# A change to a kernel

A Trainium2 kernel in Tile. Each change is traced through the code before it is run; then its result is given, and at the end why.

## The inputs

The reference program's inputs, by name, type and shape:

~~~text
L0_attn_x: float32 [2, 2048, 256]
L0_attn_means: float32 [8, 256]
L0_attn_prompt_weight: float32 [16, 256]
L0_attn_x_proj_weight: float32 [64, 256]
L0_attn_dt_projs_weight: float32 [256, 32]
L0_attn_dt_projs_bias: float32 [256]
L0_attn_A_logs: float32 [256, 16]
L0_attn_Ds: float32 [256]
L0_ffn_w_gate: float32 [256, 8]
L0_ffn_w1: float32 [8, 256, 512]
L0_ffn_w3: float32 [8, 256, 512]
L0_ffn_w2: float32 [8, 512, 256]
~~~

## The kernel

This version passes the check below. Parts that the changes do not touch are left out, as marked.

~~~python
from contextlib import ExitStack
import concourse.bass as bass
import concourse.tile as tile
from concourse import mybir
from concourse._compat import with_exitstack
from concourse.ap import dram_disjoint_views
from concourse.masks import make_identity, make_upper_triangular
F32 = mybir.dt.float32
BF16 = mybir.dt.bfloat16
I32 = mybir.dt.int32
AF = mybir.ActivationFunctionType
ALU = mybir.AluOpType
AX = mybir.AxisListType
PSUM = bass.MemoryType.PSUM
DRAM = bass.MemoryType.DRAM
P = 128
CH = 512
LN_EPS = 1e-5
NORM_EPS_SQ = 1e-24
LOWEST = -3.0e38
@with_exitstack
def scan_moe_kernel(
    ctx: ExitStack,
    tc: tile.TileContext,
    x: bass.AP,
    choosers: bass.AP,
    prompt_wT: bass.AP,
    x_proj_wT: bass.AP,
    dt_wT: bass.AP,
    dt_bias: bass.AP,
    a_logs: bass.AP,
    ds_: bass.AP,
    w_up: bass.AP,
    w_down: bass.AP,
    out: bass.AP,
):
    nc = tc.nc
    B, L, D = x.shape
    E = w_up.shape[0]
    K = choosers.shape[2] - E
    NS = prompt_wT.shape[1]
    R = dt_wT.shape[0]
    H = w_down.shape[2] * P // D
    J = L // P
    ND = D // P
    NH = H // P
    NCH = L // CH
    JC = CH // P
    XP = R + 2 * NS
    TS = P
    NT = (2 * B * L - E) // TS + E
    SH = 4
    MID = (E + 1) / 2
    HC = CH // 2
    BJ = B * J
    assert K == E == 8 and R == 32 and L % CH == 0 and H == CH
    NQ = 4
    Q = NS // NQ
    G = P // Q
    assert Q * G == P and G == 32
    cst = ctx.enter_context(tc.tile_pool(name="cst", bufs=1))
    lst = ctx.enter_context(tc.tile_pool(name="lst", bufs=4))
    pre = ctx.enter_context(tc.tile_pool(name="pre", bufs=4))
    prep = ctx.enter_context(tc.tile_pool(name="prep", bufs=2))
    scn = ctx.enter_context(tc.tile_pool(name="scn", bufs=2))
    ffn = ctx.enter_context(tc.tile_pool(name="ffn", bufs=2))
    ps_s = ctx.enter_context(tc.tile_pool(name="ps_s", bufs=1, space=PSUM))
    ps_t = ctx.enter_context(tc.tile_pool(name="ps_t", bufs=2, space=PSUM))
    ps_h = ctx.enter_context(tc.tile_pool(name="ps_h", bufs=1, space=PSUM))
    ps_m = ctx.enter_context(tc.tile_pool(name="ps_m", bufs=2, space=PSUM))
    front = ctx.enter_context(ExitStack())
    tok = front.enter_context(tc.tile_pool(name="tok", bufs=8))
    sml = front.enter_context(tc.tile_pool(name="sml", bufs=1))
    dram = ctx.enter_context(tc.tile_pool(name="dram", bufs=1, space=DRAM))
    w_row = cst.tile([P, NT], I32, name="w_row")
    line_of = [cst.tile([P, J], I32, name=f"line_of{b}") for b in range(B)]
    token_of = cst.tile([P, NT], I32, name="token_of")
    first = [cst.tile([K, NCH], F32, name=f"first{b}") for b in range(B)]
    ROWS = B * L + TS
    xn_d = dram.tile([ROWS, D + SH], F32, name="xn")
    out_rows = out.rearrange("b l d -> (b l) d")
    bc_d = [
        [dram.tile([2 * NS, CH], F32, name=f"bc{b}_{c}") for c in range(NCH)] for b in range(B)
    ]
    traced = nc.cur_bb.bb.instructions
    start_of_order = len(traced)
    def keep_order(instructions):
        order = {}
        for ins in instructions:
            if ins.engine in order:
                tc.add_manual_dep(ins, order[ins.engine].name, behind, reason="in the order of the text")
            order[ins.engine] = ins
    KE = K + E
    chosen_by = cst.tile([P, ND, KE], F32, name="chosen_by")
# ... lines 95 to 97 left out
    def load_x(b: int, j0: int, pool=tok):
        xt = pool.tile([P, JC, D + SH], F32, tag="tok", name="xt")
        nc.sync.dma_start(xt[:, :, 0:D], x_rows[b][:, j0 : j0 + JC, :])
        return xt
    xts = [load_x(b, j0) for b in range(B) for j0 in range(0, J, JC)]
    ident = cst.tile([P, P], F32, name="ident")
    make_identity(nc, ident)
    for xt in xts:
        nc.gpsimd.memset(xt[:, :, D:], 0.0)
    before = cst.tile([P, P], F32, name="before")
    make_upper_triangular(nc, before, val=1.0, diag=False)
    ones = cst.tile([P, P], F32, name="ones")
    nc.vector.memset(ones, 1.0)
    mask = cst.tile([P, G], F32, name="mask")
    nc.vector.tensor_reduce(mask, ident.rearrange("p (t n) -> p t n", n=Q), AX.X, ALU.add)
    idx_l = sml.tile([P, BJ, K], F32, name="idx_l")
    nc.gpsimd.iota(
        idx_l, pattern=[[0, BJ], [1, K]], base=-K, channel_multiplier=0,
        allow_small_or_imprecise_dtypes=True,
    )
    BK = B * K
    idx_m = sml.tile([P, BK, J], F32, name="idx_m")
    nc.gpsimd.iota(
        idx_m.rearrange("p (b k) j -> p b k j", b=B), pattern=[[0, B], [1, K], [0, J]], base=-K,
        channel_multiplier=0, allow_small_or_imprecise_dtypes=True,
    )
    keep = sml.tile([P, BK, J], F32, name="keep")
    nc.vector.memset(keep, 1.0)
    nc.vector.memset(keep[:, :, 0:1], 0.0)
    keep2 = sml.tile([P, E, BJ], F32, name="keep2")
    nc.vector.memset(keep2, 1.0)
    nc.vector.memset(keep2[:, :, 0:1], 0.0)
    idx_t = cst.tile([P, NT], F32, name="idx_t")
    nc.gpsimd.iota(
        idx_t, pattern=[[1, NT]], base=0, channel_multiplier=0,
        allow_small_or_imprecise_dtypes=True,
    )
    LC = 8
    idx_p = cst.tile([P, P, LC], BF16, name="idx_p")
    nc.gpsimd.iota(
        idx_p, pattern=[[1, P], [0, LC]], base=0, channel_multiplier=0,
        allow_small_or_imprecise_dtypes=True,
    )
    part_p = cst.tile([P, B], F32, name="part_p")
    nc.gpsimd.iota(
        part_p, pattern=[[P, B]], base=0, channel_multiplier=1, allow_small_or_imprecise_dtypes=True
    )
    part_j = cst.tile([P, J], BF16, name="part_j")
    nc.gpsimd.iota(
        part_j, pattern=[[1, J]], base=1, channel_multiplier=0, allow_small_or_imprecise_dtypes=True
    )
    spare = cst.tile([P, 1], F32, name="spare")
    nc.gpsimd.iota(
        spare, pattern=[[0, 1]], base=B * L + 1, channel_multiplier=1,
        allow_small_or_imprecise_dtypes=True,
    )
    zero = cst.tile([P, D + SH], F32, name="zero")
    nc.vector.memset(zero, 0.0)
    te8 = cst.tile([P, NT], F32, name="te8")
    n_used = cst.tile([P, 1], I32, name="n_used")
    row_p = cst.tile([P, 1], F32, name="row_p")
    nc.gpsimd.iota(
        row_p, pattern=[[0, 1]], base=0, channel_multiplier=1, allow_small_or_imprecise_dtypes=True
    )
    NW = 3
    w13_sb = [cst.tile([P, 2 * ND * H], F32, name=f"w13_{i}") for i in range(NW - 1)]
    w2_sb = [cst.tile([P, NH * D], F32, name=f"w2_{i}") for i in range(NW - 1)]
    at = cst.tile([K, CH], F32, name="at")
    nc.gpsimd.iota(
        at, pattern=[[1, CH]], base=0, channel_multiplier=0, allow_small_or_imprecise_dtypes=True
    )
    begins = cst.tile([K, NCH], F32, name="begins")
    nc.gpsimd.iota(
        begins, pattern=[[-CH, NCH]], base=0, channel_multiplier=0,
        allow_small_or_imprecise_dtypes=True,
    )
    pwT = cst.tile([P, ND, NS], F32, name="pwT")
    nc.sync.dma_start(pwT, prompt_wT.rearrange("(h p) s -> p h s", p=P))
    xpT = cst.tile([P, ND, XP], F32, name="xpT")
    nc.sync.dma_start(xpT, x_proj_wT.rearrange("(h p) c -> p h c", p=P))
    dtT = cst.tile([XP + R, D], F32, name="dtT")
    for t in range(2):
        nc.sync.dma_start(dtT[t * XP : t * XP + R, :], dt_wT)
    bias = cst.tile([P, ND], F32, name="bias")
    nc.sync.dma_start(bias, dt_bias)
    drow = cst.tile([P, D], F32, name="drow")
    nc.sync.dma_start(drow, ds_.partition_broadcast(P))
    na = cst.tile([P, ND, NS], F32, name="na")
    nc.sync.dma_start(na, a_logs)
    nc.sync.dma_start(xn_d[B * L :, :], zero)
    def rsqrt(r, v, shape):
        guess = sml.tile(shape, I32, tag="rs_g", name="rs_g")
        nc.vector.tensor_scalar(guess, v[:].bitcast(I32), 1, None, ALU.logical_shift_right)
        nc.vector.tensor_scalar(
            r[:].bitcast(I32), guess, -1.0, float(0x5F3759DF), ALU.mult, ALU.add
        )
        t = sml.tile(shape, F32, tag="rs_t", name="rs_t")
        for _ in range(3):
            nc.vector.scalar_tensor_tensor(t, v, -0.5, r, ALU.mult, ALU.mult)
            nc.vector.tensor_mul(t, t, r)
            nc.vector.scalar_tensor_tensor(r, t, 1.5, r, ALU.add, ALU.mult)
    sq = sml.tile([P, ND, K], F32, tag="sq_m", name="sq_m")
    nc.vector.tensor_mul(sq, chosen_by[:, :, 0:K], chosen_by[:, :, 0:K])
    pk = ps_m.tile([P, KE + K], F32, tag="m", name="pk")
# ... lines 202 to 205 left out
    chooser = cst.tile([P, ND, G], F32, name="chooser")
    nc.vector.memset(chooser, 0.0)
    nc.vector.scalar_tensor_tensor(
        chooser[:, :, 0:KE], pk[:, 0:KE].unsqueeze(1).to_broadcast([P, ND, KE]), -1.0 / D, chosen_by, ALU.mult,
        ALU.add,
    )
    m_len = sml.tile([P, K], F32, tag="m_len", name="m_len")
    nc.vector.tensor_scalar_max(m_len, pk[:, KE:], NORM_EPS_SQ)
    m_scale = sml.tile([P, K], F32, tag="m_scale", name="m_scale")
    rsqrt(m_scale, m_len, [P, K])
    def small_weights():
        cp = cst.tile([K, XP], F32, name="cp")
        nc.vector.memset(cp, 0.0)
        differ = cst.tile([P, ND, K], F32, name="differ")
        nc.vector.tensor_copy(differ[:, :, 0:1], chosen_by[:, :, 0:1])
        nc.vector.tensor_sub(differ[:, :, 1:], chosen_by[:, :, 1:K], chosen_by[:, :, 0 : K - 1])
        pc = ps_m.tile([K, NS], F32, tag="m", name="pc")
# ... lines 223 to 228 left out
        nc.vector.tensor_scalar_mul(na, na, -1.0)
        return cp
    def over(v, last_dim):
        return v.unsqueeze(2).to_broadcast([P, v.shape[1], last_dim])
    def first_of_max(v, m, i):
        n = v.shape[1]
        nc.vector.tensor_reduce(m, v, AX.X, ALU.max)
        c = sml.tile([P, n, K], F32, tag="fm_c", name="fm_c", bufs=2)
        nc.vector.tensor_tensor(c, v, over(m, K), ALU.is_equal)
        nc.vector.tensor_mul(c, c, idx_l[:, 0:n, :])
        nc.vector.tensor_reduce(i, c, AX.X, ALU.min)
    def list_tokens(place, of_batch, width: int, tag: str, factors, between=()):
        n = place.shape[1]
        lo_hi = []
        for what, op, by in (("lo", ALU.bitwise_and, P - 1), ("hi", ALU.logical_shift_right, 7)):
            v = lst.tile([P, n], I32, tag=f"{tag}i", name="v", bufs=1)
            nc.vector.tensor_scalar(v, place, by, None, op)
            f = lst.tile([P, n], BF16, tag=f"{tag}{what}", name="f", bufs=1)
            nc.vector.tensor_copy(f, v)
            lo_hi.append(f)
        lo, hi = lo_hi
        pl = ps_m.tile([P, 2, width], F32, tag="m", name="pl")
        for m in range(n // LC):
            own = slice(m * LC, (m + 1) * LC)
            one, num = factors(width)
            nc.vector.tensor_tensor(
                one, idx_p, lo[:, own].unsqueeze(1).to_broadcast([P, P, LC]), ALU.is_equal
            )
            nc.vector.tensor_tensor(
                num[:, 2], idx_p[:, 0:width, :], hi[:, own].unsqueeze(1).to_broadcast([P, width, LC]),
                ALU.is_equal,
            )
            b = of_batch[m]
            j0 = m * LC % J
            nc.scalar.activation(num[:, 0], num[:, 2], AF.Copy, scale=part_p[:, b : b + 1])
            nc.vector.tensor_mul(
                num[:, 1], num[:, 2],
                part_j[:, j0 : j0 + LC].unsqueeze(1).to_broadcast([P, width, LC]),
            )
            for i in range(LC):
                nc.tensor.matmul(
                    pl, lhsT=one[:, :, i], rhs=num[:, 0:2, :, i],
                    start=m == 0 and i == 0, stop=m == n // LC - 1 and i == LC - 1,
                )
            if m < len(between):
                between[m]()
        by_p = lst.tile([P, width], F32, tag=f"{tag}h", name="by_p", bufs=1)
        nc.vector.tensor_scalar_mul(by_p, pl[:, 0, :], float(J))
        tokens = lst.tile([P, width], F32, tag=f"{tag}t", name="tokens", bufs=1)
        nc.vector.tensor_add(tokens, by_p, pl[:, 1, :])
        return tokens
    def front_factors(width: int):
        one = tok.tile([P, P, LC], BF16, tag="tok", name="one")
        num = tok.tile([P, 3, width, LC], BF16, tag="tok", name="num")
        return one, num
    def late_factors(width: int):
        one = lst.tile([P, P, LC], BF16, tag="one", name="one", bufs=1)
        num = lst.tile([P, 3, width, LC], BF16, tag="num", name="num", bufs=1)
        return one, num
    by_chooser = [ps_h.tile([P, CH], F32, tag=f"h{b}", name="by_chooser") for b in range(B)]
    scores = [ps_s.tile([P, JC, JC, G], F32, tag=f"y{b}", name="scores") for b in range(B)]
    st = sml.tile([P, BJ, 6], F32, tag="st", name="st")
    xTs = {}
    def take_stats(k: int):
        for i in range(JC):
            nc.vector.bn_stats(st[:, k * JC + i, :], xts[k][:, i, 0:D])
    def turn_rows(k: int):
        xTs[k] = prep.tile([P, ND, CH], F32, tag="du" if k % 2 else "dl", name="xT")
        for h in range(ND):
            pool, tag = ((ps_m, "m"), (ps_t, "t"))[h]
            pt = pool.tile([P, JC, P], F32, tag=tag, name="pt_x")
            for i in range(JC):
                nc.tensor.transpose(pt[:, i, :], xts[k][:, i, h * P : (h + 1) * P], ident)
            nc.scalar.copy(xTs[k][:, h, :], pt.rearrange("p i t -> p (i t)"))
    def score(ks):
        for h in range(ND):
            for k in ks:
                b, r0 = k * JC // J, k % (J // JC) * G
                nc.tensor.matmul(
                    by_chooser[b][r0 : r0 + G, :], lhsT=chooser[:, h, :], rhs=xTs[k][:, h, :],
                    start=h == 0, stop=h == ND - 1,
                )
    def turn_scores(b: int):
        scT = scn.tile([P, CH], F32, tag="ht", name="scT", bufs=4)
        nc.scalar.copy(scT, by_chooser[b])
        for i in range(JC):
            nc.tensor.transpose(scores[b][:, :, i, :], scT[:, i * P : (i + 1) * P], ident)
    def of_batch(b: int):
        return scores[b].rearrange("p a i c -> p (a i) c")
    def find_norm():
        nm = sml.tile([P, BJ], F32, tag="nm", name="nm")
        nc.vector.tensor_add(nm, st[:, :, 1], st[:, :, 4])
        nc.vector.tensor_scalar_mul(nm, nm, -0.5)
        df = sml.tile([P, BJ], F32, tag="df", name="df")
        nc.vector.tensor_sub(df, st[:, :, 1], st[:, :, 4])
        nc.vector.tensor_mul(df, df, df)
        ve = sml.tile([P, BJ], F32, tag="ve", name="ve")
# ... lines 326 to 328 left out
        rstd = sml.tile([P, BJ], F32, tag="rstd", name="rstd")
        rsqrt(rstd, ve, [P, BJ])
        nr = sml.tile([P, BJ], F32, tag="nr", name="nr")
        nc.vector.tensor_mul(nr, nm, rstd)
        return nm, rstd, nr
    def normalize(k: int, on_act: bool):
        for i in range(JC):
            j = k * JC + i
            row = xts[k][:, i, 0:D]
            if on_act:
                nc.scalar.activation(
# ... lines 340 to 346 left out
        nc.sync.dma_start(
            xn_d[b * L : (b + 1) * L, :].rearrange("(p j) d -> p j d", j=J)[:, j0 : j0 + JC, :],
            xts[k],
        )
    def count_members():
        sc = sml.tile([P, BJ, K], F32, tag="sc", name="sc")
        for b in range(B):
            nc.vector.tensor_tensor(
                sc[:, b * J : (b + 1) * J, :], of_batch(b)[:, :, 0:K],
                m_scale.unsqueeze(1).to_broadcast([P, J, K]), ALU.mult,
            )
        bm = sml.tile([P, BJ], F32, tag="bm", name="bm")
        bk = sml.tile([P, BJ], F32, tag="bk", name="bk")
        first_of_max(sc, bm, bk)
        oh = sml.tile([P, BK, J], F32, tag="both", name="oh")
        nc.vector.tensor_tensor(
            oh.rearrange("p (b k) j -> p b k j", b=B), idx_m.rearrange("p (b k) j -> p b k j", b=B),
            bk.rearrange("p (b j) -> p b j", b=B).unsqueeze(2).to_broadcast([P, B, K, J]),
            ALU.is_equal,
        )
        cum = sml.tile([P, BK, J], F32, tag="cum2", name="cum")
# ... lines 368 to 371 left out
        tot = sml.tile([P, BK], F32, tag="tot", name="tot")
        nc.vector.tensor_copy(tot, cum[:, :, J - 1])
        return oh, cum, tot
    def sort_tokens(oh, cum, tot):
        pn = ps_m.tile([P, 2 * BK + B], F32, tag="m", name="pn")
# ... lines 377 to 383 left out
        cnt = sml.tile([P, BK], F32, tag="cnt", name="cnt")
        nc.vector.tensor_copy(cnt, pn[:, BK : 2 * BK])
        base = sml.tile([P, BK], F32, tag="base", name="base")
        for b in range(B):
            own = slice(b * K, (b + 1) * K)
            nc.vector.tensor_tensor_scan(
                base[:, own], ones[:, 0:K], cnt[:, own], 0.0, ALU.mult, ALU.add
            )
        nc.vector.tensor_sub(base, base, cnt)
        nc.vector.scalar_tensor_tensor(base, base, -1.0, pn[:, 0:BK], ALU.add, ALU.add)
        cntT = sml.tile([K, B], F32, tag="cntT", name="cntT")
        nc.vector.tensor_copy(cntT, pn[0:K, 2 * BK : 2 * BK + B])
        po = ps_m.tile([K, B], F32, tag="m", name="po")
        nc.tensor.matmul(po, lhsT=before[0:K, 0:K], rhs=cntT, start=True, stop=True)
        fst = sml.tile([K, B], F32, tag="fst", name="fst")
        nc.vector.tensor_copy(fst, po)
        nc.vector.tensor_tensor(cum, cum, over(base, J), ALU.add)
        nc.vector.tensor_mul(cum, cum, oh)
        posf = sml.tile([P, BJ], F32, tag="posf", name="posf")
# ... lines 403 to 406 left out
        pos = cst.tile([P, BJ], I32, name="pos")
        nc.vector.tensor_copy(pos, posf)
        for b in range(B):
            nc.vector.tensor_scalar(first[b], begins, fst[:, b : b + 1], None, ALU.add)
        return pos
    def list_rows(b: int, pos):
        own = slice(b * J, (b + 1) * J)
        tokens = list_tokens(
            pos[:, own], [b] * (J // LC), J, "s", late_factors
        )
        nc.vector.tensor_scalar(line_of[b], tokens, -1.0, None, ALU.add)
    lg = sml.tile([P, BJ, E], F32, tag="lg", name="lg")
    oh_e = sml.tile([P, 2, BJ, E], F32, tag="oh", name="oh_e")
    best = [sml.tile([P, BJ], F32, tag=f"best{i}", name="best") for i in range(2)]
    which = [sml.tile([P, BJ], F32, tag=f"which{i}", name="which") for i in range(2)]
    both = sml.tile([P, E, BJ], F32, tag="both", name="both")
# ... lines 423 to 440 left out
    def route():
# ... lines 442 to 444 left out
        cum = sml.tile([P, E, BJ], F32, tag="cum2", name="cum2")
# ... lines 446 to 449 left out
        tot = sml.tile([P, E], F32, tag="tot2", name="tot2")
        nc.vector.tensor_copy(tot, cum[:, :, BJ - 1])
        pn = ps_m.tile([P, 2 * E], F32, tag="m", name="pn2")
# ... lines 453 to 455 left out
        n_i = sml.tile([P, E], I32, tag="n_i", name="n_i")
# ... lines 457 to 460 left out
        nt = sml.tile([P, E], F32, tag="nt", name="nt")
        nc.vector.tensor_copy(nt, n_i)
        end = sml.tile([P, E], F32, tag="end", name="end")
        nc.vector.tensor_tensor_scan(end, ones[:, 0:E], nt, 0.0, ALU.mult, ALU.add)
        base = sml.tile([P, E], F32, tag="base2", name="base2")
# ... lines 466 to 469 left out
        at = sml.tile([P, 2, BJ, E], F32, tag="at", name="at_slot")
        for i in range(2):
            nc.vector.tensor_mul(at[:, i], oh[:, i], cum.rearrange("p e j -> p j e"))
        sf = sml.tile([P, 2, BJ], F32, tag="sf", name="sf")
        nc.vector.tensor_reduce(sf, at, AX.X, ALU.add)
        slot = sml.tile([P, 2 * BJ], I32, tag="slot", name="slot")
        nc.vector.tensor_copy(slot, sf.rearrange("p i j -> p (i j)"))
        def find_weights():
            ge = sml.tile([P, NT, E], F32, tag="ge", name="ge")
# ... lines 479 to 481 left out
            te = sml.tile([P, NT], F32, tag="te", name="te")
# ... lines 483 to 486 left out
            held = sml.tile([P, NT], F32, tag="held", name="held")
# ... lines 488 to 494 left out
        def find_shares():
            share = sml.tile([P, BJ, SH], F32, tag="share", name="share")
# ... lines 497 to 518 left out
        none = sml.tile([P, NT], F32, tag="none", name="none")
        nc.vector.tensor_scalar(none, tokens, 0.0, spare, ALU.is_equal, ALU.mult)
        nc.vector.scalar_tensor_tensor(token_of, tokens, -1.0, none, ALU.add, ALU.add)
    def gather_scan(b: int, c: int):
        xs = pre.tile([P, JC, D + SH], F32, tag="tok", name="xs")
        for i in range(JC):
            q = c * JC + i
            nc.gpsimd.indirect_dma_start(
                out=xs[:, i, :], out_offset=None, in_=xn_d,
                in_offset=bass.IndirectOffsetOnAxis(ap=line_of[b][:, q : q + 1], axis=0),
            )
        return xs
    class Piece:
        def __init__(self, b: int, c: int):
            self.b, self.c = b, c
            self.zs, self.ys, self.bts = [None] * NQ, [None] * ND, [None] * NQ
        def gather(self):
            self.xs = gather_scan(self.b, self.c)
        def turn(self, h: int):
            if h == 0:
                self.u = pre.tile([P, ND, CH], F32, tag="tok", name="u")
            pt = ps_m.tile([P, JC, P], F32, tag="m", name="pt_u")
            for i in range(JC):
                nc.tensor.transpose(pt[:, i, :], self.xs[:, i, h * P : (h + 1) * P], ident)
            nc.scalar.copy(self.u[:, h, :], pt.rearrange("p i t -> p (i t)"))
        def find_members(self):
            b, c = self.b, self.c
            self.member = scn.tile([K, CH], F32, tag="member", name="member", bufs=1)
            nc.vector.tensor_scalar(self.member, at, first[b][:, c : c + 1], None, ALU.is_ge)
        def project(self, h: int):
            if h == 0:
                self.px = ps_m.tile([2 * XP, HC], F32, tag="m", name="px")
            for t in range(2):
                nc.tensor.matmul(
                    self.px[t * XP : (t + 1) * XP, :], lhsT=xpT[:, h, :],
                    rhs=self.u[:, h, t * HC : (t + 1) * HC], start=h == 0, stop=False,
                )
        def end_projection(self):
            for t in range(2):
                nc.tensor.matmul(
                    self.px[t * XP : (t + 1) * XP, :], lhsT=cp,
                    rhs=self.member[:, t * HC : (t + 1) * HC], start=False, stop=True,
                )
            self.xd = prep.tile([2 * XP, HC], F32, tag="xd", name="xd")
# ... lines 563 to 568 left out
        def load_z(self, q: int):
            z = scn.tile([P, CH // G, G], F32, tag=f"z{q}", name="z", bufs=1)
            rows = bc_d[self.b][self.c][NS + q * Q : NS + (q + 1) * Q, :]
            nc.sync.dma_start(
                z.rearrange("p a t -> p (a t)"),
                rows.unsqueeze(0).to_broadcast([G, Q, CH]),
            )
            self.zs[q] = z
        def mask_z(self, q: int):
            z = self.zs[q]
            nc.vector.tensor_mul(z, z, mask.unsqueeze(1).to_broadcast([P, CH // G, G]))
        def load_b(self, q: int, parts: int = 1):
            bt = scn.tile([P, Q, CH], F32, tag="b", name="bt")
            n = Q // parts
            for i in range(0, Q, n):
                nc.sync.dma_start(
                    bt[:, i : i + n, :],
                    bc_d[self.b][self.c][q * Q + i : q * Q + i + n, :].partition_broadcast(P),
                )
            self.bts[q] = bt
        def size_products(self):
            self.pd = [ps_m.tile([P, ND, HC], F32, tag="m", name="pd") for _ in range(2)]
            for h in range(ND):
                for t in range(2):
                    nc.tensor.matmul(
                        self.pd[t][:, h, :], lhsT=dtT[t * XP : t * XP + R, h * P : (h + 1) * P],
                        rhs=self.xd[t * XP : t * XP + R, :], start=True, stop=True,
                    )
        def size(self):
            self.size_products()
            self.step_size(0)
            self.step_size(1)
        def step_size(self, t: int):
            if t == 0:
                self.e = pre.tile([P, ND, CH], F32, tag="tok", name="e")
                self.r = pre.tile([P, ND, CH], F32, tag="tok", name="r")
            own = slice(t * HC, (t + 1) * HC)
            for h in range(ND):
                for to, f in ((self.e, AF.Abs), (self.r, AF.Relu)):
                    nc.scalar.activation(to[:, h, own], self.pd[t][:, h, :], f, bias=bias[:, h : h + 1])
        def decay_of_one(self, h: int):
            if h == 0:
                self.w = scn.tile([P, ND, CH], F32, tag="w", name="w", bufs=1)
            nc.scalar.activation(self.e[:, h, :], self.e[:, h, :], AF.Exp, scale=-1.0)
            nc.scalar.activation(self.w[:, h, :], self.e[:, h, :], AF.Identity, bias=ones[:, 0:1])
        def log(self):
            self.dl = prep.tile([P, ND, CH], F32, tag="dl", name="dl")
            nc.scalar.activation(self.dl, self.w, AF.Ln)
        def series(self, i: int):
            if i == 0:
                nc.vector.scalar_tensor_tensor(
                    self.e, self.w, 1.0, self.e, ALU.subtract, ALU.subtract
                )
            elif i == 1:
                nc.vector.tensor_sub(self.r, self.r, self.e)
            elif i == 2:
                nc.vector.tensor_add(self.dl, self.dl, self.r)
            else:
                self.du = prep.tile([P, ND, CH], F32, tag="du", name="du")
                nc.vector.tensor_mul(self.du, self.dl, self.u)
        def size_first(self):
            self.size_products()
            self.e = pre.tile([P, ND, CH], F32, tag="tok", name="e")
            self.r = pre.tile([P, ND, CH], F32, tag="tok", name="r")
            self.w = scn.tile([P, ND, CH], F32, tag="w", name="w", bufs=1)
            self.dl = prep.tile([P, ND, CH], F32, tag="dl", name="dl")
            self.du = prep.tile([P, ND, CH], F32, tag="du", name="du")
# ... lines 636 to 653 left out
                    self.e[:, h, :], self.w[:, h, :], 1.0, self.e[:, h, :], ALU.subtract, ALU.subtract
                )
                nc.vector.tensor_sub(self.r[:, h, :], self.r[:, h, :], self.e[:, h, :])
            for h in range(ND):
                nc.vector.tensor_add(self.dl[:, h, :], self.dl[:, h, :], self.r[:, h, :])
                nc.vector.tensor_mul(self.du[:, h, :], self.dl[:, h, :], self.u[:, h, :])
        def weigh_rows(self):
            rows = self.xs[:, :, 0:D]
            nc.vector.tensor_mul(rows, rows, drow.unsqueeze(1).to_broadcast([P, JC, D]))
        def add_weighted(self):
            add_rows(
                [
                    (line_of[self.b][:, self.c * JC + i : self.c * JC + i + 1], self.xs[:, i, 0:D])
                    for i in range(JC)
                ],
            )
        def take_sums(self, h: int):
            if h == 0:
                self.yt = late.tile([P, JC, D], F32, tag="yt", name="yt", bufs=2)
            nc.scalar.copy(self.yt[:, :, h * P : (h + 1) * P], self.ys[h])
        def take_block(self, h: int, i: int):
            nc.scalar.copy(self.yt[:, i, h * P : (h + 1) * P], self.ys[h][:, i, :])
        def add_block(self, i: int, first: bool):
            q = self.c * JC + i
            add_rows([(line_of[self.b][:, q : q + 1], self.yt[:, i, :])], again=not first)
        def add_sums(self):
            add_rows(
                [
                    (line_of[self.b][:, self.c * JC + i : self.c * JC + i + 1], self.yt[:, i, :])
                    for i in range(JC)
                ],
            )
    carry = cst.tile([P, NQ, ND, Q], F32, name="carry")
    class Step:
        def __init__(self, piece: Piece, q: int, h: int):
            self.piece, self.q, self.h = piece, q, h
            self.da, self.bu, self.ht = [None] * Q, [None] * Q, [None] * JC
        def decay(self, i: int):
            n = self.q * Q + i
            self.da[i] = scn.tile([P, CH], F32, tag="da", name="da", bufs=6)
            nc.scalar.activation(
                self.da[i], self.piece.dl[:, self.h, :], AF.Exp, scale=na[:, self.h, n : n + 1]
            )
        def feed(self, i: int):
            self.bu[i] = scn.tile([P, CH], F32, tag="bu", name="bu", bufs=3)
            nc.vector.tensor_mul(
                self.bu[i], self.piece.du[:, self.h, :], self.piece.bts[self.q][:, i, :]
            )
        def scan(self, i: int):
            p, q, h = self.piece, self.q, self.h
            if i == 0:
                self.hs = late.tile([P, CH, Q], F32, tag="hs", name="hs", bufs=3)
            start = carry[:, q, h, i : i + 1] if p.c else 0.0
            nc.vector.tensor_tensor_scan(
                self.hs[:, :, i], self.da[i], self.bu[i], start, ALU.mult, ALU.add
            )
        def keep_last(self):
            if self.piece.c < NCH - 1:
                nc.scalar.copy(carry[:, self.q, self.h, :], self.hs[:, CH - 1, :])
        def turn(self, i: int):
            pt = ps_t.tile([P, P // G, P], F32, tag="t", name="pt_s")
            for j in range(P // G):
                t0 = i * P + j * G
                nc.tensor.transpose(
                    pt[:, j, :], self.hs[:, t0 : t0 + G, :].rearrange("p t n -> p (t n)"), ident
                )
            self.ht[i] = scn.tile([P, P // G, P], F32, tag="ht", name="ht", bufs=4)
            nc.scalar.copy(self.ht[i], pt)
        def contract(self, i: int):
            p, q = self.piece, self.q
            if q == 0 and i == 0:
                p.ys[self.h] = ps_s.tile([P, JC, P], F32, tag=f"y{self.h}", name=f"y{self.h}")
            for j in range(P // G):
                nc.tensor.matmul(
                    p.ys[self.h][j * G : (j + 1) * G, i, :],
                    lhsT=p.zs[q][:, i * (P // G) + j, :], rhs=self.ht[i][:, j, :],
                    start=q == 0 and i == 0, stop=q == NQ - 1, skip_group_check=True,
                )
    after = mybir.DependencyInfo(mybir.DependencyClass.Sync, mybir.DependencyReason.DATA)
    behind = mybir.DependencyInfo(mybir.DependencyClass.NoSync, mybir.DependencyReason.DATA)
    adding, earlier = [], []
    def wait_for_adds(ins):
        for other in adding:
            tc.add_manual_dep(ins, other.name, after, reason="rows added")
    def add_rows(parts, again: bool = False):
        if again:
            now = list(adding)
            adding[:] = earlier
        else:
            now = []
            earlier[:] = adding
        for numbers, rows in parts:
            ins = nc.gpsimd.indirect_dma_start(
                out=out_rows, out_offset=bass.IndirectOffsetOnAxis(ap=numbers, axis=0),
                in_=rows, in_offset=None, compute_op=ALU.add, bounds_check=B * L - 1, oob_is_err=False,
            ).ins
            for other in now:
                tc.declare_no_dep(ins, other, reason="different rows")
            wait_for_adds(ins)
            now.append(ins)
        adding[:] = now
    up_rows = w_up.rearrange("e p c -> (e p) c")
    down_rows = w_down.rearrange("e p c -> (e p) c")
    class Tile:
        def __init__(self, t: int):
            self.t = t
        def fetch(self, to, rows):
            nc.gpsimd.indirect_dma_start(
                out=to[self.t % NW], out_offset=None, in_=rows,
                in_offset=bass.IndirectOffsetOnAxis(ap=w_row[:, self.t : self.t + 1], axis=0),
                bounds_check=E * P - 1, oob_is_err=False,
            )
        def load_up(self):
            self.fetch(w13_sb, up_rows)
        def load_down(self):
            self.fetch(w2_sb, down_rows)
        def load_rows(self):
            self.xg = ffn.tile([P, D + SH], F32, tag="xg", name="xg_sb", bufs=4)
            nc.gpsimd.indirect_dma_start(
                out=self.xg, out_offset=None, in_=xn_d,
                in_offset=bass.IndirectOffsetOnAxis(ap=token_of[:, self.t : self.t + 1], axis=0),
            )
        def turn(self):
            xg = self.xg
            pt = ps_m.tile([P, ND, P], F32, tag="m", name="pt_g")
            for h in range(ND):
                nc.tensor.transpose(pt[:, h, :], xg[:, h * P : (h + 1) * P], ident)
            self.xT = ffn.tile([P, ND, TS], F32, tag="xT", name="xT")
            nc.scalar.copy(self.xT, pt)
            self.own = ffn.tile([P, 1], F32, tag="own", name="own", bufs=6)
            nc.scalar.activation(
                self.own, xg[:, D : D + 1], AF.Identity, bias=xg[:, D + 1 : D + 2],
                scale=te8[:, self.t : self.t + 1],
            )
        def up(self, i: int):
# ... lines 789 to 791 left out
            p = ps_h.tile([P, NH, TS], F32, tag=f"h{i}", name=f"p{i}_ps")
# ... lines 793 to 798 left out
            if i == 0:
                self.p1 = p
                self.s = ffn.tile([P, NH, TS], F32, tag="t", name="t_sb")
# ... lines 802 to 804 left out
        def silu(self):
            nc.vector.scalar_tensor_tensor(self.s, self.s, 1.0, self.p1, ALU.add, ALU.mult)
        def gate(self):
            self.g = ffn.tile([P, NH, TS], F32, tag="g", name="g")
            nc.vector.scalar_tensor_tensor(self.g, self.s, 0.5, self.p3, ALU.mult, ALU.mult)
        def down(self):
            w2 = w2_sb[self.t % NW].rearrange("p (f d) -> p f d", f=NH)
            py = ps_m.tile([P, D], F32, tag="m", name="py")
            for f in range(NH):
                nc.tensor.matmul(
                    py, lhsT=self.g[:, f, :], rhs=w2[:, f, :], start=f == 0, stop=f == NH - 1
                )
            yo = ffn.tile([P, D], F32, tag="yo", name="yo", bufs=3)
            nc.scalar.activation(yo, py, AF.Copy, scale=self.own)
            add_rows([(token_of[:, self.t : self.t + 1], yo)])
    pieces = [Piece(b, c) for b in range(B) for c in range(NCH)]
    tiles = [Tile(t) for t in range(NT)]
    n_x = len(xts)
    acc_rows = [(out_rows[r : r + CH, :], x.rearrange("b l d -> (b l) d")[r : r + CH, :]) for r in range(0, B * L, CH)]
    def begin_sums(k: int):
        nc.sync.dma_start(*acc_rows[k])
    for k in range(n_x):
        take_stats(k)
        turn_rows(k)
        if k % 2 == 0 and k:
            score((k - 2, k - 1))
        if k == n_x // 2:
            turn_scores(0)
        if k < n_x // 2:
            begin_sums(k)
    score((n_x - 2, n_x - 1))
    turn_scores(1)
    nm, rstd, nr = find_norm()
    for k in range(n_x - 1):
        normalize(k, True)
    for b in range(B):
# ... lines 841 to 845 left out
    list_rows(0, pos)
    pieces[0].gather()
    cp = small_weights()
    for k in range(n_x // 2, n_x):
        begin_sums(k)
    front.close()
    late = ctx.enter_context(tc.tile_pool(name="late", bufs=1))
    w13_sb.append(late.tile([P, 2 * ND * H], F32, name=f"w13_{NW - 1}"))
    w2_sb.append(late.tile([P, NH * D], F32, name=f"w2_{NW - 1}"))
    tiles[NW - 1].load_up()
    tiles[NW - 1].load_down()
    NSUB = Q
    steps = [Step(p, q, h) for p in pieces for q in range(NQ) for h in range(ND)]
    SP_ = NQ * ND
    later = {}
    now = 0
    def vector_work(t: int):
        for when in sorted(later):
            later[when] = [(u, do) for u, do in later[when] if u > t or do()]
    def part_up(t: int, i: int):
        def do():
            vector_work(t - 1)
            tiles[t].up(i)
            later.setdefault(now + 2, []).append((t, tiles[t].silu if i == 0 else tiles[t].gate))
            if i == 1 and t + NW < n_dealt:
                tiles[t + NW].load_up()
        return do
    def part_down(t: int):
        def do():
            if t + 2 < n_dealt:
                turn_tile(t + 2)
            vector_work(t)
            tiles[t].down()
            if t + NW < n_dealt:
                tiles[t + NW].load_down()
        return do
    def turn_tile(t: int):
        tiles[t].turn()
        if t + NW < n_dealt:
            tiles[t + NW].load_rows()
    N_LAST = 3
# ... lines 887 to 890 left out
            jobs += [part_up(t, 0), part_up(t, 1)]
        if t > 0:
            jobs.append(part_down(t - 1))
    turn_tile(0)
    turn_tile(1)
    p = pieces[0]
    lead = [
        [], [p.find_members], [], [lambda: p.turn(0), lambda: p.turn(1)],
        [lambda: p.project(0), lambda: p.project(1), p.end_projection, lambda: p.load_b(0, Q), p.size_first,
         *(lambda q=q: p.load_z(q) for q in range(NQ))],
        [], [],
    ]
    ahead = len(lead)
    for n, more in enumerate(lead):
        jobs[n]()
        for do in more:
            do()
        now += 1
        for _, do in later.pop(now, []):
            do()
    for i in range(Q):
        steps[0].decay(i)
    steps[0].feed(0)
    given = ahead
    n_places = NSUB * (len(steps) - 1)
    plan = {}
    n_all = NSUB * (len(steps) + 1)
    on_pe, on_dve = [0.0] * n_all, [0.0] * n_all
    behind_down = []
    def size_now():
        while behind_down and (given % 3 == 2 or given == len(jobs)):
            behind_down.pop(0)()
    def at_place(step: int, place: int, do, pe: float = 0.0, dve: float = 0.0):
        step, place = step + place // NSUB, place % NSUB
        plan.setdefault((step, place), []).append(do)
        on_pe[step * NSUB + place] += pe
        on_dve[step * NSUB + place] += dve
    for n, p in enumerate(pieces):
        s0 = n * SP_
        for q in range(1, NQ):
            at_place(max(s0 + 2 * q - 3, 0), NSUB - 1 if n or q > 1 else 0, lambda p=p, q=q: p.load_b(q))
        if n:
            s1 = s0 - SP_
            at_place(max(s1 - 1, 0), 1 if n > 1 else 0, p.gather)
            at_place(s1 + 3, 2, lambda p=p: behind_down.append(p.size), 1.1)
            for h in range(ND):
                at_place(s1 + 1, 2 + h, lambda p=p, h=h: p.turn(h), 0.5)
                at_place(s1 + 2, 1 + 2 * h, lambda p=p, h=h: p.project(h), 0.55)
                at_place(s1, 18 + 2 * h, lambda p=p, h=h: p.decay_of_one(h))
            at_place(s1, 23, p.log)
            for i, place in enumerate((23, 24, 26, 28)):
                at_place(s1, place, lambda p=p, i=i: p.series(i), 0.0, 1.1)
            at_place(s1 + 2, 0, p.find_members, 0.0, 0.5)
            at_place(s1 + 3, 0, p.end_projection, 0.55)
            for q, load, use in ((0, 16, 22), (1, 20, 27), (2, 29, 33), (3, 37, 41)):
                at_place(s1, load, lambda p=p, q=q: p.load_z(q))
                at_place(s1, use, lambda p=p, q=q: p.mask_z(q), 0.0, 0.6)
            at_place(s1 + 5, NSUB - 1, lambda p=p: p.load_b(0))
            at_place(s1 + 2, 2, p.weigh_rows, 0.0, 1.1)
            at_place(s1 + 3, 0, p.add_weighted)
        s2 = s0 + SP_
        at_place(s2, 0, lambda p=p: p.take_sums(0))
        if n + 1 < len(pieces):
            at_place(s2, 3, lambda p=p: p.take_sums(1))
            at_place(s2 + 1, 0, p.add_sums)
    at_place(0, 1, pieces[0].weigh_rows, 0.0, 1.1)
    at_place(0, 3, pieces[0].add_weighted)
    at_place(1, 1, lambda: pieces[0].mask_z(0), 0.0, 0.6)
    at_place(2, 3, lambda: list_rows(1, pos), 2.5, 4.0)
    for q in range(1, NQ):
        at_place(2 * q - 1, 2, lambda q=q: pieces[0].mask_z(q), 0.0, 0.6)
    for n in range(NSUB * len(steps)):
        on_dve[n] += 1.75
        if n >= NSUB:
            on_pe[n] += (0.0, 0.9, 0.9, 1.1)[n % NSUB]
    PART, PART_DVE = 2.05, 0.5
# ... lines 967 to 969 left out
    for k in range(len(steps)):
        step = steps[k]
        before_ = steps[k - 1] if k else None
        for i in range(NSUB):
            if i + 1 < NSUB:
# ... lines 975 to 978 left out
            if before_:
                if i == 0:
                    before_.keep_last()
                elif i < 3:
                    before_.turn(2 * i - 2)
                    before_.turn(2 * i - 1)
                else:
                    for n in range(JC):
# ... lines 987 to 1017 left out
    with tc.If(used > n_dealt):
        for t in tiles[n_dealt:]:
            t.load_up()
            t.load_down()
            t.load_rows()
            t.turn()
            t.up(0)
            t.silu()
# ... lines 1026 to 1030 left out
    for do in ends:
        do()
    last_step, p = steps[-1], pieces[-1]
    for i in range(JC):
        last_step.turn(i)
        if i:
            last_step.contract(i - 1)
# ... lines 1038 to 1040 left out
    p.take_block(ND - 1, JC - 1)
    p.add_block(JC - 1, False)
    keep_order(nc.cur_bb.bb.instructions[start_of_order:])
def kernel(
# ... lines 1045 to 1047 left out
):
# ... lines 1049 to 1051 left out
    def columns(v):
        v = np.asarray(v)
        return v.reshape(-1, P, *v.shape[1:]).swapaxes(0, 1)
    def rows(w):
        w = np.asarray(w)
        return w.reshape(w.shape[0], -1, P, w.shape[2]).swapaxes(1, 2).reshape(w.shape[0], P, -1)
    ins = {
        "x": L0_attn_x,
        "choosers": columns(np.concatenate([np.asarray(L0_attn_means).T, np.asarray(L0_ffn_w_gate)], axis=1)),
        "prompt_wT": np.asarray(L0_attn_prompt_weight).T,
        "x_proj_wT": np.asarray(L0_attn_x_proj_weight).T,
        "dt_wT": np.asarray(L0_attn_dt_projs_weight).T,
        "dt_bias": columns(L0_attn_dt_projs_bias),
        "a_logs": columns(L0_attn_A_logs),
        "ds": np.asarray(L0_attn_Ds)[None],
        "w_up": np.concatenate([rows(L0_ffn_w1), rows(L0_ffn_w3)], axis=2),
        "w_down": rows(L0_ffn_w2),
    }
    ins = {f"in_{k}_dram": np.ascontiguousarray(v) for k, v in ins.items()}
    nc = bacc.Bacc("TRN2", target_bir_lowering=False, num_devices=1)
    args = [
        nc.dram_tensor(k, v.shape, mybir.dt.from_np(v.dtype), kind="ExternalInput").ap()
# ... lines 1074 to 1076 left out
    args.append(nc.dram_tensor("out_0_dram", shape, F32, kind="ExternalOutput").ap())
    with tile.TileContext(nc) as tc:
        scan_moe_kernel(tc, *args)
    r = run_bass_kernel_spmd(nc, [ins], core_ids=[0])
    return r.results[0]["out_0_dram"]
~~~

## The check

Each version is built for the chip and then run in the instruction-level simulator with its race detector on. The run must end, and the outputs must be finite and agree with the reference within bounds. A version can fail by a data race, a semaphore race, a deadlock, NaN or inf, wrong values, a read of memory that it has not written, or a refusal by the build. The simulator fills memory that was never written with NaN and refuses most reads of bytes that still belong to an earlier tile. Tile gives a tile its slot at its first write; tiles of one tag take their slots in the order in which the code first writes them, while other ready work may be reordered; a deadlock over slots is found when the kernel is built.

## Change 1, to the kernel above

~~~diff
--- before.py
+++ after.py
@@ -68,8 +68,9 @@
     ps_t = ctx.enter_context(tc.tile_pool(name="ps_t", bufs=2, space=PSUM))
     ps_h = ctx.enter_context(tc.tile_pool(name="ps_h", bufs=1, space=PSUM))
     ps_m = ctx.enter_context(tc.tile_pool(name="ps_m", bufs=2, space=PSUM))
+    rows_of = ctx.enter_context(ExitStack())
+    tok = rows_of.enter_context(tc.tile_pool(name="tok", bufs=9, side="right"))
     front = ctx.enter_context(ExitStack())
-    tok = front.enter_context(tc.tile_pool(name="tok", bufs=8))
     sml = front.enter_context(tc.tile_pool(name="sml", bufs=1))
     dram = ctx.enter_context(tc.tile_pool(name="dram", bufs=1, space=DRAM))
     w_row = cst.tile([P, NT], I32, name="w_row")
@@ -79,6 +80,7 @@
     ROWS = B * L + TS
     xn_d = dram.tile([ROWS, D + SH], F32, name="xn")
     out_rows = out.rearrange("b l d -> (b l) d")
+    out_lines = out.rearrange("b (n i) d -> (b n) (i d)", i=JC)
     bc_d = [
         [dram.tile([2 * NS, CH], F32, name=f"bc{b}_{c}") for c in range(NCH)] for b in range(B)
     ]
@@ -182,6 +184,8 @@
     nc.sync.dma_start(bias, dt_bias)
     drow = cst.tile([P, D], F32, name="drow")
     nc.sync.dma_start(drow, ds_.partition_broadcast(P))
+    lines = cst.tile([P, BJ // JC], I32, name="lines")
+    nc.gpsimd.iota(lines, pattern=[[L // JC, B], [1, J // JC]], base=0, channel_multiplier=J // JC)
     na = cst.tile([P, ND, NS], F32, name="na")
     nc.sync.dma_start(na, a_logs)
     nc.sync.dma_start(xn_d[B * L :, :], zero)
@@ -278,8 +282,8 @@
         nc.vector.tensor_add(tokens, by_p, pl[:, 1, :])
         return tokens
     def front_factors(width: int):
-        one = tok.tile([P, P, LC], BF16, tag="tok", name="one")
-        num = tok.tile([P, 3, width, LC], BF16, tag="tok", name="num")
+        one = scn.tile([P, P, LC], BF16, tag="da", name="one", bufs=6)
+        num = pre.tile([P, 3, width, LC], BF16, tag="tok", name="num")
         return one, num
     def late_factors(width: int):
         one = lst.tile([P, P, LC], BF16, tag="one", name="one", bufs=1)
@@ -657,16 +661,6 @@
             for h in range(ND):
                 nc.vector.tensor_add(self.dl[:, h, :], self.dl[:, h, :], self.r[:, h, :])
                 nc.vector.tensor_mul(self.du[:, h, :], self.dl[:, h, :], self.u[:, h, :])
-        def weigh_rows(self):
-            rows = self.xs[:, :, 0:D]
-            nc.vector.tensor_mul(rows, rows, drow.unsqueeze(1).to_broadcast([P, JC, D]))
-        def add_weighted(self):
-            add_rows(
-                [
-                    (line_of[self.b][:, self.c * JC + i : self.c * JC + i + 1], self.xs[:, i, 0:D])
-                    for i in range(JC)
-                ],
-            )
         def take_sums(self, h: int):
             if h == 0:
                 self.yt = late.tile([P, JC, D], F32, tag="yt", name="yt", bufs=2)
@@ -702,7 +696,7 @@
         def scan(self, i: int):
             p, q, h = self.piece, self.q, self.h
             if i == 0:
-                self.hs = late.tile([P, CH, Q], F32, tag="hs", name="hs", bufs=3)
+                self.hs = states.tile([P, CH, Q], F32, tag="hs", name="hs")
             start = carry[:, q, h, i : i + 1] if p.c else 0.0
             nc.vector.tensor_tensor_scan(
                 self.hs[:, :, i], self.da[i], self.bu[i], start, ALU.mult, ALU.add
@@ -735,7 +729,7 @@
     def wait_for_adds(ins):
         for other in adding:
             tc.add_manual_dep(ins, other.name, after, reason="rows added")
-    def add_rows(parts, again: bool = False):
+    def add_rows(parts, again: bool = False, to=out_rows, last: int = B * L - 1):
         if again:
             now = list(adding)
             adding[:] = earlier
@@ -744,8 +738,8 @@
             earlier[:] = adding
         for numbers, rows in parts:
             ins = nc.gpsimd.indirect_dma_start(
-                out=out_rows, out_offset=bass.IndirectOffsetOnAxis(ap=numbers, axis=0),
-                in_=rows, in_offset=None, compute_op=ALU.add, bounds_check=B * L - 1, oob_is_err=False,
+                out=to, out_offset=bass.IndirectOffsetOnAxis(ap=numbers, axis=0),
+                in_=rows, in_offset=None, compute_op=ALU.add, bounds_check=last, oob_is_err=False,
             ).ins
             for other in now:
                 tc.declare_no_dep(ins, other, reason="different rows")
@@ -821,6 +815,17 @@
     tiles = [Tile(t) for t in range(NT)]
     n_x = len(xts)
     acc_rows = [(out_rows[r : r + CH, :], x.rearrange("b l d -> (b l) d")[r : r + CH, :]) for r in range(0, B * L, CH)]
+    weighted = [tok.tile([P, JC, D + SH], F32, tag="tok", name="weighted"), *xts]
+    weighted = [t.rearrange("p i c -> p (i c)")[:, 0 : JC * D] for t in weighted]
+    def weigh_rows(k: int):
+        nc.vector.tensor_mul(
+            weighted[k].rearrange("p (i d) -> p i d", d=D), xts[k][:, :, 0:D],
+            drow.unsqueeze(1).to_broadcast([P, JC, D]),
+        )
+    def add_weighted():
+        add_rows(
+            [(lines[:, k : k + 1], weighted[k]) for k in range(n_x)], to=out_lines, last=B * L // JC - 1
+        )
     def begin_sums(k: int):
         nc.sync.dma_start(*acc_rows[k])
     for k in range(n_x):
@@ -894,11 +899,14 @@
     turn_tile(0)
     turn_tile(1)
     p = pieces[0]
+    def weigh(k: int):
+        return lambda: weigh_rows(k)
     lead = [
-        [], [p.find_members], [], [lambda: p.turn(0), lambda: p.turn(1)],
-        [lambda: p.project(0), lambda: p.project(1), p.end_projection, lambda: p.load_b(0, Q), p.size_first,
+        [weigh(0), weigh(1)], [p.find_members, weigh(2)], [weigh(3)],
+        [lambda: p.turn(0), lambda: p.turn(1), weigh(4)],
+        [weigh(5), weigh(6), weigh(7), lambda: p.project(0), lambda: p.project(1), p.end_projection, lambda: p.load_b(0, Q), p.size_first,
          *(lambda q=q: p.load_z(q) for q in range(NQ))],
-        [], [],
+        [add_weighted], [],
     ]
     ahead = len(lead)
     for n, more in enumerate(lead):
@@ -908,6 +916,8 @@
         now += 1
         for _, do in later.pop(now, []):
             do()
+    rows_of.close()
+    states = ctx.enter_context(tc.tile_pool(name="states", bufs=3, side="right"))
     for i in range(Q):
         steps[0].decay(i)
     steps[0].feed(0)
@@ -946,15 +956,11 @@
                 at_place(s1, load, lambda p=p, q=q: p.load_z(q))
                 at_place(s1, use, lambda p=p, q=q: p.mask_z(q), 0.0, 0.6)
             at_place(s1 + 5, NSUB - 1, lambda p=p: p.load_b(0))
-            at_place(s1 + 2, 2, p.weigh_rows, 0.0, 1.1)
-            at_place(s1 + 3, 0, p.add_weighted)
         s2 = s0 + SP_
         at_place(s2, 0, lambda p=p: p.take_sums(0))
         if n + 1 < len(pieces):
             at_place(s2, 3, lambda p=p: p.take_sums(1))
             at_place(s2 + 1, 0, p.add_sums)
-    at_place(0, 1, pieces[0].weigh_rows, 0.0, 1.1)
-    at_place(0, 3, pieces[0].add_weighted)
     at_place(1, 1, lambda: pieces[0].mask_z(0), 0.0, 0.6)
     at_place(2, 3, lambda: list_rows(1, pos), 2.5, 4.0)
     for q in range(1, NQ):
~~~

### Trace

**1. The diff, hunk by hunk.**
- a. `tok` moves from `front` to a new stack `rows_of`; `bufs` 8→9, `side="right"`.
- b. New DRAM view `out_lines`, JC rows to a line.
- c. New I32 tile `lines` [P, BJ//JC], written by a GpSimd iota.
- d. `front_factors`: `one` moves to `scn` tag "da" (bufs=6), `num` to `pre` tag "tok" (bufs=4).
- e. `Piece.weigh_rows` and `Piece.add_weighted` removed.
- f. `hs` moves from `late` to pool `states`.
- g. `add_rows` takes `to` and `last`.
- h. List `weighted`: one new tok tile plus `xts`, flat views; new `weigh_rows(k)`, `add_weighted()`.
- i. `lead` gains `weigh(0..7)` and `add_weighted`.
- j. `rows_of.close()`, then `states` opens, bufs=3, right side.
- k. Four `at_place` entries removed.

**2. Sizes.** `Step.turn` makes P//G = 4 transposes of G·Q = 128 columns, so Q=4 and NS=16. `pool, tag = (...)[h]` has two entries, so ND=2 and D=256; JC=4. `weigh(0..7)` needs n_x=8, which agrees with the old `bufs=8`. So BJ=32, B=2 (`turn_scores(0)`, `turn_scores(1)`), J=16, L=2048. One `xt` is 4·260·4 = 4160 B per partition.

**3. Index arithmetic of `lines`.** Definition of `x_rows` is left out; the printed store in `normalize` puts `xts[k]` at `"(p j) d -> p j d"`, `[:, j0 : j0 + JC, :]`. So xts[k][p, i] is token b·L + 16p + j0 + i, with k = 4b + n, j0 = 4n.
- `out_lines` has B·L/JC = 1024 lines of 1024 floats; line = b·512 + 4p + n.
- The iota gives 512·b + n + 4·p, column 4b + n = k.
- k=0, p=0: line 0, rows 0–3. k=3, p=127: 511, rows 2044–2047. k=5, p=10: 553, rows 2212–2215 = 2048+160+4. k=7, p=127: 1023 = `last`.

All 1024 values differ, so the scatter rule of unique indices in the Trainium skill, "DMA: Bandwidth & Descriptors", is met, and `declare_no_dep` among the eight DMAs is true. The `out` AP of `lines` is two-dimensional against a two-entry pattern; `idx_m` is rearranged to match its pattern while `lines` is not. The element counts agree (2·4 = 8); whether the builder demands matching dims is not printed. Left open, small.

**4. The shifted buffer.** weighted[0] is the new tile, weighted[k] = xts[k−1] for k=1..8; only 0..7 are used. `weigh_rows(k)` reads `xts[k][:, :, 0:D]` and writes floats 0..1023 of weighted[k].
- k=0: reads xts[0], writes the new tile.
- k=1: reads xts[1], overwrites xts[0], read by weigh(0) just before.
- k=7: reads xts[7], overwrites xts[6].

Is any xts[k−1] overwritten before its weigh? The text order is 0,1 | 2 | 3 | 4 | 5,6,7, ascending, all on VectorE, with write-after-read tracked per tile. Input and output are different tiles each time. The `xn_d` store reads xts[k−1] earlier under the same tile name, so the overwrite waits for it. `add_weighted` reads floats 0..1023 only, all written; the new tile's unwritten floats 1024..1039 are never read.

**5. Same values as before?** The old code multiplied rows gathered from `xn_d` by `drow`. `xn_d` is stored from `xts[k]`, normalised in place (`row = xts[k][:, i, 0:D]`). The printed loop covers k=0..6; the last call is left out, before `front.close()`. All weighs come later in the text. Every token was gathered once, so the sum Ds·xn per token is unchanged. The old weigh ran after `turn(h)` read `xs`, so `u` was unweighted then and stays so.

**6. Slots of `tok`.** Eight `xts` stay live until `add_weighted`, plus `weighted`: nine tiles, nine slots. `front_factors` no longer draws from `tok`, which would have needed a tenth slot and closed a cycle. No wait arises.

**7. `front_factors` in its new tags.** `one` is 128·8·2 = 2048 B, equal to `da` (512·4). It is used before the first `decay`; BJ·2/LC = 8 trips over six slots, each slot freed by its matmuls on TensorE. NT = (8192−8)//128 + 8 = 71, so `num` is 3·71·8·2 = 3408 B, under the 4160 B of `pre` "tok": no growth. Can `num` wait for a `pre` slot held by `xs`? The call to `list_tokens` in `route` is left out; it precedes `front.close()`. At most `pieces[0].xs` holds one of four slots then, leaving three that `num` cycles through, each released by matmuls that need nothing from `xs`. If `num` comes first, `xs` waits only on those matmuls. Later xs, u, e, r make four, as in the passing code, and `xs` is now released earlier, after `turn(1)`, since hunks e and k drop its later readers.

**8. SBUF space.**
- Front phase: growth is one slot, about 4 KiB (4160 B), while `late` is not yet open.
- Before: `late` held w13_2 (2·2·512·4 = 8192), w2_2 (4·256·4 = 4096), yt (2·4096 = 8192), hs (3·8192 = 24576): 45056 B, with `tok` closed.
- Now, during `lead`: `late` 20480 B plus `tok` 9·4160 = 37440 B gives 57920 B, 12864 B above the old late phase.
- Old front phase held `tok` 33280 B plus `sml`; so the new lead phase fits whenever `sml` ≥ 24640 B, or slack covers the gap. Printed `sml` tiles: about ten of 1024 B, fm_c 2×1024, oh_e and at 2048 each, ge 2272, st 768, smaller ones: roughly 20–24 KiB.
- After `rows_of.close()`: 20480 + 24576, as before.

The lead phase is thus within a few KiB of the old front peak, as is the new front phase. The full total is not formed here; an overflow at build is possible, not shown.

**9. Pool order.** `rows_of` closes while `late` is open, but `tok` is alone on the right side, and `states` opens there after it closes. First `hs` write reuses `tok` bytes: the pool release depends on all accessors, the eight add DMAs included, so the first scan waits for them. Do those DMAs wait on anything behind that scan? They wait on the weighs, on `lines`, on `begin_sums` and on `adding` from earlier `Tile.down` calls, all earlier in the text, and `keep_order` follows the text. No cycle.

**10. Ordering on `out`.** An accumulate beside another write of the same bytes loses data, per the same skill page. `wait_for_adds(ins)` gives each new DMA a Sync edge to earlier adds, and `adding[:] = now` makes later adds wait on all eight. Against `begin_sums`, `out_lines` is a view of the same tensor `out`, tracked as `out_rows` was; all eight copies precede in the text. The removed blocks took away only their links in the `adding` chain, which each later call rebuilds.

**11. Operand legality.** The weigh has two SBUF fp32 inputs from partition 0. The indirect DMA is on GpSimd, source SBUF contiguous 1024 floats (4096 B) per partition, matching one line; below the CCE limit of 2048 elements. Index column is I32 [P,1].

**12. Weighing.** No certain fault was found. Possible ones, by when met: an SBUF overflow at build (step 8), the iota shape (step 3). The riskiest new access is the overwrite of xts[k−1] by `weigh_rows(k)` and its scatter into `out_lines`; the ascending order in `lead` and `wait_for_adds(ins)` close it. The version is expected to pass.

Verdict before the run: it passes the check (chance of passing: 66 in 100).

### Result

The version passed the check. It also gave the right result on a Trainium2 chip.

## Why change 1 passed

A near version deadlocked:

~~~text
DeadlockException: Deadlock detected!
Tile num_536 (needed by I-538, InstTensorTensor from kernel.py::261) is waiting for a slot of tag 'tok' of pool 'tok' (bufs=9); all of that tag's slots are held by one_535, xt_110, xt_112, xt_114, xt_116, xt_118, xt_120, xt_122, xt_124.
If the tiles on a line above must be live at the same time, raise bufs= for their tag or give some of them another tag.
  line 1085, in kernel: with tile.TileContext(nc) as tc:
~~~

From that version to this one:

~~~diff
--- before.py
+++ after.py
@@ -283,6 +283,6 @@
         return tokens
     def front_factors(width: int):
-        one = tok.tile([P, P, LC], BF16, tag="tok", name="one")
-        num = tok.tile([P, 3, width, LC], BF16, tag="tok", name="num")
+        one = scn.tile([P, P, LC], BF16, tag="da", name="one", bufs=6)
+        num = pre.tile([P, 3, width, LC], BF16, tag="tok", name="num")
         return one, num
     def late_factors(width: int):
@@ -907,5 +907,5 @@
         [weigh(5), weigh(6), weigh(7), lambda: p.project(0), lambda: p.project(1), p.end_projection, lambda: p.load_b(0, Q), p.size_first,
          *(lambda q=q: p.load_z(q) for q in range(NQ))],
-        [], [],
+        [add_weighted], [],
     ]
     ahead = len(lead)
@@ -917,5 +917,4 @@
         for _, do in later.pop(now, []):
             do()
-    add_weighted()
     rows_of.close()
     states = ctx.enter_context(tc.tile_pool(name="states", bufs=3, side="right"))
~~~

The change keeps the eight `xts` alive past `normalize`: `weigh_rows` reads all eight in `lead` and overwrites seven, and `add_weighted` scatters from those seven and from `weighted`. Pool `tok` has `bufs=9`, so one slot is spare, meant for `weighted`. The place most easily broken is `front_factors`, which needs `one` and `num` live together for `matmul(pl, lhsT=one[:, :, i], rhs=num[:, 0:2, :, i], ...)`.

The near version left both in `tok.tile(..., tag="tok")`. The message lists nine holders: `one_535` and eight `xt`. `num_536` needs a tenth slot for I-538, the `is_equal` write into `num[:, 2]` at line 261, the first write of `num`. `one` is freed only by matmuls that read `num`. The `xt` tiles are freed only after the weighs, and these stand behind that write: `weigh_rows(0)` makes the first write of `weighted`, a later tile of the same tag, and each further weigh overwrites the tile that the one before it reads. The build found this cycle, so no program reached a chip.

The deciding rule comes from the message and the code: tiles of one tag that must be live together cannot outnumber `bufs`. The lines `one = scn.tile(..., tag="da", ..., bufs=6)` and `num = pre.tile(..., tag="tok", ...)` leave `tok` with nine tiles for nine slots. The other difference, the move of `add_weighted` into `lead`, does not touch the cycle: the call follows all eight weighs in both versions.

The original kernel had the blamed lines too, with `bufs=8`. There each `xt` had its last printed reader in the store to `xn_d`, which returned the slots in time.

The trace in hindsight. The forecast was right. Step 6 decided it: nine tiles, nine slots, `front_factors` out of `tok`. Step 12 ranked the overwrite of `xts[k−1]` as riskiest instead.

One false detail, step 6: "Eight `xts` stay live until `add_weighted`". Seven do (`xts[0..6]`); `xts[7]` is last read by `weigh_rows(7)`. The count of nine stands.

Left-out lines carried steps 3 (`x_rows`), 5 (last `normalize`) and 7 (the `list_tokens` call in `route`, width 71). Step 8's `sml` sum was an estimate: its ten 1024 B tiles share eight slots. Steps 9 and 10 assumed how pool release and the `out_lines` view are tracked.

The pass settles SBUF space and the iota shape of `lines`; the chip run also gave right values.

To carry over. When a change moves the last reader of pooled tiles later, list every other tile drawn from that tag in between and count those that must be live together against `bufs`. Check whether the releasing instructions stand behind the waiting write in the forced order.
